# A change to a kernel

A Trainium2 kernel in raw Bass. Each change is traced through the code before it is run; then its result is given, and at the end why.

## The inputs

From the reference program:

~~~python
kernel_name = 'mk_macaron_d2_jaxref_r8_595ff7'
~~~

The reference program's inputs, by name, type and shape:

~~~text
L0_attn_x: float32 [4, 1024, 128]
L0_attn_Wq: float32 [128, 128]
L0_attn_Wk: float32 [128, 128]
L0_attn_Wv: float32 [128, 128]
L0_attn_Wo: float32 [128, 128]
L0_attn_norm_w: float32 [128]
L0_ffn_Wg: float32 [128, 8]
L0_ffn_W1: float32 [8, 128, 256]
L0_ffn_W2: float32 [8, 256, 128]
L1_attn_key_in: float32 [256, 4, 128]
L1_attn_value_in: float32 [256, 4, 128]
L1_attn_ln_g: float32 [128]
L1_attn_ln_b: float32 [128]
L1_attn_Wu: float32 [256, 128]
L1_attn_bu: float32 [256]
L1_attn_Wv: float32 [256, 128]
L1_attn_bv: float32 [256]
L1_attn_Wb: float32 [128, 128]
L1_attn_bb: float32 [128]
L1_attn_qqw: float32 [128]
L1_attn_qqb: float32 [128]
L1_attn_qkw: float32 [128]
L1_attn_qkb: float32 [128]
L1_attn_lqw: float32 [128]
L1_attn_lqb: float32 [128]
L1_attn_lkw: float32 [128]
L1_attn_lkb: float32 [128]
L1_attn_Wo: float32 [128, 256]
L1_attn_bo: float32 [128]
L1_attn_w_rel: float32 [127]
L1_ffn_Wr: float32 [8, 128]
L1_ffn_W1: float32 [8, 128, 512]
L1_ffn_b1: float32 [8, 512]
L1_ffn_W2: float32 [8, 512, 128]
L1_ffn_b2: float32 [8, 128]
~~~

## The kernel

This version passes the check below. Parts that the changes do not touch are left out, as marked.

~~~python
from contextlib import ExitStack
import concourse.bass as bass
from concourse import mybir
F32 = mybir.dt.float32
BF16 = mybir.dt.bfloat16
F16 = mybir.dt.float16
I32 = mybir.dt.int32
ALU = mybir.AluOpType
ACT = mybir.ActivationFunctionType
AX = mybir.AxisListType.X
ds = bass.ds
P = 128
# ... lines 13 to 23 left out
def program(nc, d, out):
# ... lines 25 to 36 left out
    with ctx:
# ... lines 38 to 126 left out
        BODY = 8
        AHEAD = 4
        YRING = 4
# ... lines 130 to 311 left out
        def ln_scalar(act, s, after=None):
# ... lines 313 to 356 left out
        gathered = [sem(f"gathered{k}") for k in range(BODY)]
# ... lines 358 to 363 left out
        GATHERED, YSTORED, BROUGHT = [[0] for k in range(BODY)], [[0] for r in range(YRING)], [0]
# ... lines 365 to 368 left out
        for name, k in (("moe0", 1), ("moe2", 1), ("moe3", 2), ("moe6", 2)):
# ... lines 370 to 375 left out
            for i in range(BODY):
                mine = [t for t in range(PAIRS[k]) if t % BODY == i]
                GATHERED[i].append(GATHERED[i][-1] + sum(16 * tiles_of(k, t) for t in mine if k == 2))
# ... lines 379 to 393 left out
        def moe(stage, ln, index, FC, w1, w2, wr, bias, top2, order, lg=None):
# ... lines 395 to 403 left out
            s.update(ln=ln, FC=FC, w1=w1, w2=w2, wr=wr, bias=bias, top2=top2, index=index, order=order, K=K, tiles=n)
            s["xdram"], s["ydram"] = xdram[stage], ydram[stage]
            s["layer"] = index
# ... lines 407 to 419 left out
        def moe_tensor(pe, s, weights=(), biases=False):
# ... lines 421 to 424 left out
            if biases:
# ... lines 426 to 471 left out
            def turn(t, c, k, js=(0, 1)):
# ... lines 473 to 475 left out
                else:
                    pe.wait_ge(gathered[k % BODY], GATHERED[k % BODY][s["index"]] + 32 * (c + k // BODY) + 16 * len(js))
# ... lines 478 to 598 left out
        def moe_vector(dve, s, early=None):
# ... lines 600 to 778 left out
            def finish(t, c, k):
                dve.wait_ge(*s.at("down", t + 1 + RINGS["down"]))
                turns = BODY // YRING * c + k // YRING
                if K == 1:
                    dve.wait_ge(scattered[k % YRING], SCATTERED[k % YRING][s["index"]] + 32 * turns)
                else:
                    dve.wait_ge(ystored[k % YRING], YSTORED[k % YRING][s["index"]] + 16 * turns)
# ... lines 786 to 808 left out
        def combine(dve, s, quad, next_stats):
            K, tiles = s["K"], s["order"][QUAD * quad:QUAD * (quad + 1)]
            gates = [small[:, 3, :], small[:, 4, :]]
            for k in range(K):
                for i, t in enumerate(tiles):
# ... lines 814 to 816 left out
                    else:
                        dve.wait_ge(brought[at % TOK], BROUGHT[s["index"]] + 16 * (at // TOK + 1))
# ... lines 819 to 847 left out
        def slots_sync(sp, s):
# ... lines 849 to 855 left out
            for r in range(YRING):
                sp.wait_ge(scattered[r], SCATTERED[r][s["index"] + 1])
# ... lines 858 to 880 left out
        def moe_pool(pool, s, meanwhile=None):
            if s["ln"] is not None:
                pool.wait_ge(*s.at("xrow", 16 * B))
            else:
                for i in range(2):
                    pool.wait_ge(l6[f"xrow{i}"], 16 * (NJ // 2))
            pool.wait_ge(*s.at("idx", 1))
            for t in range(s["pairs"]):
                if t >= AHEAD:
                    pool.wait_ge(*s.at("turned", t - AHEAD + 1))
                for j in range(tiles_of(s["K"], t)):
                    tile = 2 * t + j
                    nc.gpsimd.indirect_dma_start(
                        out=s["xs"][:, 2 * (t % BODY) + j], out_offset=None, in_=s["xdram"],
                        in_offset=bass.IndirectOffsetOnAxis(ap=token[:, tile:tile + 1], axis=0))\
                        .then_inc(gathered[t % BODY], 16)
            if meanwhile is not None:
                meanwhile(pool)
            for r in range(YRING):
                pool.wait_ge(ystored[r], YSTORED[r][s["index"] + 1])
        def slots_pool(pool, s, meanwhile=None):
# ... lines 902 to 917 left out
            for r in range(YRING):
                pool.wait_ge(scattered[r], SCATTERED[r][s["index"] + 1])
# ... lines 920 to 1120 left out
                    cur = ga["S"][:, i % 2] if i > 0 else ga["zero"]
                    dve.wait_ge(gl["update"], n + 1)
                    dve.wait_ge(gl["state"], n + 1)
                    nc.vector.tensor_tensor(ga["tmp"][:, i % 2], cur, bank[5][:, 0:P], ALU.subtract).then_inc(gl["dve"], 1)
                    dve.wait_ge(gl["dve"], n + 1)
                    dve.wait_ge(gl["st2"], n + 2)
                    nc.vector.tensor_scalar(ga["S"][:, (i + 1) % 2], ga["tmp"][:, i % 2], e2, e1, ALU.mult, ALU.mult)\
                        .then_inc(gl["state"], 1)
                for i in range(CH + 1):
                    if i < CH:
                        mask(i)
                    if i >= 1:
                        state(i - 1)
                    if i == CH or (last and i >= 4):
                        continue
                    half, k = 2 * b + 1 + i // 4, (1 + i // 4) % 2
                    if i % 4 == 0:
                        products(half, k, CH * b + i + 1)
                    elif i % 4 == 1:
                        inverses(half, k)
            products(0, 0, 1)
            inverses(0, 0)
            with dve.Fori(0, B - 1) as b:
                batch(b, False)
            batch(B - 1, True)
            ms, rs = nwt[:, S_VAL, :], nwt[:, S_RS, :]
            n = 0
            def done(ins):
                nonlocal n
                n += 1
                ins.then_inc(gl["rs"], 1)
                dve.wait_ge(gl["rs"], n)
            dve.wait_ge(gl["ycopied"], NT + 1)
            done(nc.vector.tensor_scalar(ms, ga["ss"][:], 1.0 / P, 1e-6, ALU.mult, ALU.add))
            newton(done, ms, *(nwt[:, i, :] for i in (S_T, S_Y, S_B)), rs)
            for g, (a, b) in enumerate(next_ln["groups"]):
                for t in range(a, b):
                    nc.vector.scalar_tensor_tensor(x[:, t, :], gy[:, t, :], rs[:, t:t + 1], x[:, t, :], ALU.mult, ALU.add)\
                        .then_inc(gl["add"], 1)
                for t in range(a, b):
                    dve.wait_ge(gl["add"], t + 1)
                    ln_stats(next_ln, [t])
                ln_moments(dve, next_ln, g)
        NJ = L // P
        au = sems("gau", "stat", "chain", "scal", "norm", "moved", "turned", "copied", "high", "low", "b", "bs", "uvp", "uv",
                  "qkp", "qkc", "dve", "z", "zt", "ztc", "o", "add", "rb", "sel", "rows")
        l6 = sems("logits6", "stat", "scal", "norm", "turned", "copied", "lg", "lgc", "hl", "xrow0", "xrow1")
        uv = arena[:, 0:4096].rearrange("p (k n f) -> p k n f", k=2, n=B)
        qk = arena[:, 4096:6144].rearrange("p (k n f) -> p k n f", k=2, n=B)
        bs = arena[:, 6144:7168].rearrange("p (k f) -> p k f", k=2)
        z = arena[:, 7168:9216].rearrange("p (k n f) -> p k n f", k=2, n=B)
        zT = arena[:, 9216:10240].rearrange("p (n c f) -> p n c f", n=B, c=2)
        junk = arena[:, 10240:11520].rearrange("p (a f) -> p a f", a=10)
        kern = sb("kern", [P, 4, 10])
        OFF = [0, 1, 3, 6]
        LAST = NJ - 1
        by_step = lambda ap: ap.rearrange("p (n j f) -> p j n f", n=B, f=P)
        x_step = x[:].rearrange("p (n j) f -> p j n f", n=B)
        step_tiles = lambda j: [NJ * n + j for n in range(B)]
        def gau_pool(pool):
            pool.wait_ge(ld["gau"], LD_GAU)
            for n in range(B):
                for i in range(2):
                    nc.gpsimd.tensor_scalar(rotqk[:, n, P * i:P * i + P], rot[:, n, :], cols[:, 3 + i:4 + i], 0.0,
                                            ALU.mult, ALU.add).then_inc(pr["gau"], 1)
                nc.gpsimd.tensor_copy(bias10[:, OFF[n]:OFF[n] + n + 1], wrel[:, 3 - n:4]).then_inc(pr["gau"], 1)
            nc.gpsimd.tensor_copy(wuvh[:], wuv).then_inc(pr["gau"], 1)
            pool.wait_ge(pr["gau"], 13)
            nc.gpsimd.tensor_tensor(wuvl[:], wuv, wuvh[:], ALU.subtract).then_inc(pr["gau"], 1)
        def gau_select(pool):
            nc.gpsimd.memset(rot_sel, 0.0).then_inc(au["sel"], 1)
            pool.wait_ge(au["sel"], 1)
            for i in range(2):
                nc.gpsimd.tensor_copy(rot_sel[:, i].rearrange("p (q f) -> p q f", q=3)[:, :, 0],
                                      cols[:, 5 + i:6 + i].to_broadcast([P, 3])).then_inc(au["sel"], 1)
        def gau_rows(pool):
            n = 0
            def done(ins):
                nonlocal n
                n += 1
# ... lines 1201 to 1206 stand in the diff
            done(nc.gpsimd.tensor_copy(rot_hi, rot_f))
            done(nc.gpsimd.tensor_copy(rot_rows[32:64], rot_hi[32:64]))
            done(nc.gpsimd.tensor_tensor(rot_f, rot_f, rot_hi, ALU.subtract))
            done(nc.gpsimd.tensor_copy(rot_rows[64:BR], rot_f[64:BR]))
        GAU_ROWS = 7
        def gau_bias(pe):
            pe.wait_ge(au["sel"], 3)
            for n in range(B):
                for i in range(2):
                    last = nc.tensor.matmul(bank[2 + n // 2][0:BR, 256 * (n % 2) + P * i:256 * (n % 2) + P * i + P],
                                            rot_sel[:, i, :], rot[:, n, :], start=True, stop=True)
            last.then_inc(au["rb"], 1)
        def gau_scalar_bias(act):
            act.wait_ge(au["rb"], 1)
            for i in range(2):
                nc.scalar.activation(rot_f[:, NMAX * i:NMAX * (i + 1)], bank[2 + i][0:BR, :], ACT.Copy).then_inc(au["rb"], 1)
        def rows6_pool(pool, j):
            x6 = xn[:].rearrange("p (n j) f -> p j n f", n=B)[:, j]
            pool.wait_ge(l6["norm"], B * (j + 1))
            if j >= 2:
                pool.wait_ge(l6[f"xrow{j % 2}"], 16 * (j // 2))
            nc.gpsimd.tensor_copy(x6hl[:, j % 2, :, 0:P], x6).then_inc(l6["hl"], 1)
            pool.wait_ge(l6["hl"], 2 * j + 1)
            nc.gpsimd.tensor_tensor(x6hl[:, j % 2, :, P:2 * P], x6, x6hl[:, j % 2, :, 0:P], ALU.subtract)\
                .then_inc(l6["hl"], 1)
        def gau_rows_pool(pool, s):
            for j in range(NJ):
                moe_bring(pool, s, j)
                if j >= 7:
                    rows6_pool(pool, j - 7)
            for j in range(NJ - 7, NJ):
                rows6_pool(pool, j)
        def rows6_sync(sp, s):
            for j in range(NJ):
                sp.wait_ge(l6["hl"], 2 * j + 2)
                sp.dma_start(s["xdram"].rearrange("(n j p) c -> j p n c", n=B, p=P)[j], x6hl[:, j % 2])\
                    .then_inc(l6[f"xrow{j % 2}"], 16)
        def gau_tensor(pe, router):
            pe.wait_ge(au["rows"], GAU_ROWS)
            def base(j):
                pe.wait_ge(au["copied"], j + 1)
                pe.wait_ge(au["high"], j + 1)
                if j >= 4:
                    pe.wait_ge(l6["lgc"], j - 3)
                nc.tensor.matmul(bank[0][:], wbT[:], by_step(xnT)[:, j], start=True, stop=True).then_inc(au["b"], 1)
            def values(j):
                pe.wait_ge(au["low"], j + 1)
                for n in range(B):
                    at = B * j + n
                    ps = bank[1 + n % 2][:]
                    tok = slice(P * j + L * n, P * j + L * n + P)
                    if at >= 2:
                        pe.wait_ge(au["uv"], at - 1)
                    nc.tensor.matmul(ps, ones_bf[0:BR, 0:P], uvrows[:], start=True, stop=False)
                    nc.tensor.matmul(ps, xh[:, tok], wuvh[:], start=False, stop=False)
                    nc.tensor.matmul(ps, xl[:, tok], wuvh[:], start=False, stop=False)
                    nc.tensor.matmul(ps, xh[:, tok], wuvl[:], start=False, stop=True).then_inc(au["uvp"], 1)
            def turn(j):
                pe.wait_ge(au["norm"], B * (j + 1))
                if j >= 1:
                    pe.wait_ge(au["bs"], j)
                for n in range(B):
                    last = nc.tensor.transpose(bank[0][:, P * n:P * n + P], x2n[:, j % 2, n], ident)
                last.then_inc(au["turned"], 1)
            def heads(j):
                pe.wait_ge(au["bs"], j + 1)
                for n in range(B):
                    if n % 2 == 0 and j >= 1:
                        pe.wait_ge(au["qkc"], 2 * (j - 1) + n // 2 + 1)
                    ps = bank[3 + n // 2][:, 256 * (n % 2):256 * (n % 2) + 256]
                    nc.tensor.matmul(ps, ones_bf[0:BR, 0:P], rot_rows[:, 2 * P * n:2 * P * (n + 1)], start=True, stop=False)
                    last = nc.tensor.matmul(ps, bs[:, j % 2, P * n:P * n + P], rotqk[:, n, :], start=False, stop=True)
                    if n % 2:
                        last.then_inc(au["qkp"], 1)
            def turn_z(j):
                pe.wait_ge(au["z"], j + 1)
                if j >= 1:
                    pe.wait_ge(au["ztc"], j)
                for n in range(B):
                    for c in range(2):
# ... lines 1287 to 1543 left out
                if moving:
                    step(S_RS)
                if mixing:
                    mixed_so_far()
                    term(2, 2)
                if moving:
                    moments_so_far()
                    moved(nc.vector.tensor_tensor(one(S_NB), one(S_NEG), one(S_RS), ALU.mult))
                    moved(nc.vector.tensor_tensor(one(S_NB + 1), one(S_NEG), one(S_RS + 1), ALU.mult))
                    moved(nc.vector.tensor_scalar(one(0), one(S_RS), 1.0, None, ALU.add))
                if mixing:
                    mixed(term(2, 3))
                if moving:
                    moments_so_far()
                    if five is not None:
                        nc.vector.memset(credit[:, 16:17], 0.0).then_inc(au["scal"], 1)
                    if six is not None:
                        nc.vector.memset(credit[:, 17:18], 0.0).then_inc(l6["scal"], 1)
                if mixing:
                    mixed_so_far()
                    mixed(term(3, 3))
                    mixed_so_far()
                    nc.vector.tensor_tensor(z[:, par], z[:, par], uv[:, par, :, EH:2 * EH], ALU.mult).then_inc(au["z"], 1)
                    dve.wait_ge(au["z"], j + 1)
            for j in range(-3, NJ + 1):
                five = j + 3 if j + 3 < NJ else None
                six = j - 1 if 0 <= j - 1 < NJ else None
                if five is not None:
                    combine(dve, s, five, stats5)
                if six is not None:
                    add(six)
                scales_and_heads(five, six, j + 1)
        W0 = dict(FC=FC0, w1=(w1h0, w1l0), w2=(w2h0, w2l0), wr=wr0[:], bias=False, top2=False)
        W1 = dict(FC=FC1, w1=(w1h1, w1l1), w2=(w2h1, w2l1), wr=wr1[:], bias=True, top2=True)
        in_order = list(range(NT))
        by_steps = [t for j in range(NJ) for t in step_tiles(j)]
        ln0 = layernorm(x, xn, [GROUP] * B, [(loaded[b], 16) for b in range(B)])
        moe0 = moe("moe0", ln0, 0, **W0, order=in_order)
        ln1 = layernorm(x, xn, [8, 24], halves=True)
        ln2 = layernorm(x, xn, [8, 8, 16])
        moe2 = moe("moe2", ln2, 1, **W0, order=in_order)
        ln3 = layernorm(x, xn, [8, 24])
        moe3 = moe("moe3", ln3, 2, **W1, order=by_steps)
        moe6 = moe("moe6", None, 3, **W1, order=in_order, lg=lg_row)
        moe6["ready"] = [(l6["lgc"], NJ)]
        stored = sem("stored")
        @block.sync
        def _(sp):
            load_sync(sp)
            fill_sync(sp, ln0)
            load_w2(sp)
            slots_sync(sp, moe0)
            slots_sync(sp, moe2)
            moe_rows_sync(sp, moe3)
            moe_sync(sp, moe3)
            rows6_sync(sp, moe6)
            moe_sync(sp, moe6)
            HALF_B = GROUP // 2
            for g in range(2 * B):
                sp.wait_ge(*moe6.at("comb", HALF_B * (g + 1)))
                sp.dma_start(out[g // 2].rearrange("(a p) n -> p a n", p=P)[:, HALF_B * (g % 2):HALF_B * (g % 2 + 1)],
                             x[:, HALF_B * g:HALF_B * (g + 1)]).then_inc(stored, 16)
            sp.wait_ge(stored, 16 * 2 * B)
        @block.gpsimd
        def _(pool):
            nc.gpsimd.memset(ones_bf[:], 1.0).then_inc(pr["pool"], 1)
            nc.gpsimd.memset(ones_f[:], 1.0).then_inc(pr["pool"], 1)
            nc.gpsimd.memset(eps[:], 0.5).then_inc(pr["pool"], 1)
            pool.wait_ge(ld["consts"], 32)
            nc.gpsimd.tensor_copy(ident_bf[:], ident).then_inc(pr["pool"], 1)
            pool.wait_ge(ld["w0"], LD_W0)
            pool.wait_ge(ld["w2"], 16 * E)
            nc.gpsimd.tensor_copy(w1h0[:], st_w1_0).then_inc(pr["w0h"], 1)
            nc.gpsimd.tensor_copy(w2h0[:], st_w2_0).then_inc(pr["w0h"], 1)
            pool.wait_ge(pr["w0h"], 2)
            nc.gpsimd.tensor_tensor(w1l0[:], st_w1_0, w1h0[:], ALU.subtract).then_inc(pr["w0l"], 1)
            nc.gpsimd.tensor_tensor(w2l0[:], st_w2_0, w2h0[:], ALU.subtract).then_inc(pr["w0l"], 1)
            slots_pool(pool, moe0, gau_pool)
            gla_pool(pool)
            rows_pool(pool)
# ... lines 1624 to 1631 stand in the diff
        @block.vector
        def _(dve):
            gla_credits(dve)
            for b in range(B):
                dve.wait_ge(loaded[b], 16)
                ln_stats(ln0, range(GROUP * b, GROUP * (b + 1)))
                ln_moments(dve, ln0, b)
            moe_vector(dve, moe0, split_low)
            combine_all(dve, moe0, ln1)
            dve.wait_ge(pr["gau"], 14)
            gla_vector(dve, ln2)
            dve.wait_ge(pr["rows"], ROWS_DONE)
            moe_vector(dve, moe2)
            combine_all(dve, moe2, ln3)
            moe_vector(dve, moe3)
            gau_vector(dve, moe3)
            moe_vector(dve, moe6)
            combine_all(dve, moe6)
        @block.scalar
        def _(act):
            act.wait_ge(pr["pool"], 4)
            ln_scalar(act, ln0)
            moe_scalar(act, moe0, split_high)
            warm(act, ACT.Silu)
            ln_scalar(act, ln1, gla_queries_scalar(act))
            gla_scalar(act, ln1)
            ln_scalar(act, ln2)
            moe_scalar(act, moe2)
            ln_scalar(act, ln3)
            gau_scalar_bias(act)
            moe_scalar(act, moe3)
            act.wait_ge(ld["gau"], LD_GAU)
            gau_scalar(act)
            moe_scalar(act, moe6)
        @block.tensor
        def _(pe):
            pe.wait_ge(ld["consts"], 32)
            moe_tensor(pe, moe0, [(pr["w0l"], 2)])
            ln_tensor(pe, ln1, gla_queries(pe, ln1))
            gla_tensor(pe, ln1)
            moe_tensor(pe, moe2)
# ... lines 1673 to 1679 stand in the diff
    import numpy as np
    import concourse.bacc as bacc
    from concourse.bass_utils import run_bass_kernel_spmd as run
    a = {k: np.asarray(v) for k, v in inputs.items()}
    c = np.ascontiguousarray
    f = np.float32
    k = np.arange(P)
    consts = np.zeros((P, C_END), f)
    consts[:, C_IDENT:C_IDENT + P] = np.eye(P, dtype=f)
    consts[:, C_NEGMASK:C_NEGMASK + P] = -(k[:, None] <= k[None, :]).astype(f)
    bits = lambda m, v=0x3f80: np.where(m, v, 0).astype(np.uint16)
    consts[:, C_STRICT:C_STRICT + P // 2] = bits(k[:, None] < k[None, :]).view(f)
    consts[:, C_BACK:C_BACK + P // 2] = bits(k[:, None] >= k[None, :], 0xbf80).view(f)
    consts[:, C_SAMEEXP:C_SAMEEXP + P // 2] = bits(k[:, None] % E == k[None, :] % E).view(f)
    consts[:, C_RANK:C_RANK + E] = (E - np.arange(E)).astype(f)[None]
    consts[:, C_RESET:C_RESET + 256] = (np.arange(256) % 32 != 0).astype(f)[None]
    consts[:, C_ROW] = k + a['L0_attn_x'].shape[0] * a['L0_attn_x'].shape[1] // 2 + 1
    half = P // 2
    inv = (f(10000.0) ** (-np.arange(half, dtype=f) / f(half))).astype(f)
    rot = np.zeros((P, 4, P), f)
    i = np.arange(half)
    for n in range(4):
        ang = (f(n) * inv).astype(f)
        s, co = np.sin(ang).astype(f), np.cos(ang).astype(f)
        rot[i, n, i] = co
        rot[i + half, n, i] = -s
        rot[i + half, n, i + half] = co
        rot[i, n, i + half] = s
    T = a['L0_attn_x'].shape[0] * a['L0_attn_x'].shape[1]
    NT = T // P
    PART = NT // 2
    tokens = P * np.arange(NT)[None] + k[:, None] - T // 2
    iotas = np.concatenate([np.broadcast_to(np.repeat(k, PART), (P, P * PART)), tokens, tokens + (tokens >= 0)], 1)
    iotas = np.ascontiguousarray(iotas.astype(np.float16)).view(np.uint16)
    uv = np.concatenate([a['L1_attn_bv'], a['L1_attn_bu']])
    tail = np.concatenate([a['L1_attn_bo'], uv])
    brows = np.concatenate([a['L1_ffn_b2'], np.zeros((E, tail.shape[0]), f)], 1)
    brows[0, -tail.shape[0]:] = tail
    b1T = a['L1_ffn_b1'].reshape(E, -1, P).transpose(2, 0, 1).reshape(P, -1)
    selector = np.zeros((3, 32, E, P), np.uint16)
    for e in range(E):
        selector[:, e, e] = 0x3f80
    selector = selector.reshape(96, E * P)
    centre = a['L1_attn_w_rel'].shape[0] // 2
    arrays = {
        "x": a['L0_attn_x'], "consts": consts, "wg": a['L0_ffn_Wg'], "w1_0": a['L0_ffn_W1'], "w2_0": a['L0_ffn_W2'],
        "wqT": a['L0_attn_Wq'].T, "wkT": a['L0_attn_Wk'].T, "wvT": a['L0_attn_Wv'].T, "woT": a['L0_attn_Wo'].T,
        "norm_w": a['L0_attn_norm_w'][:, None],
        "w1_1": a['L1_ffn_W1'], "w2_1": a['L1_ffn_W2'], "wrT": a['L1_ffn_Wr'].T,
        "brows": brows, "b1T": b1T, "selector": selector,
        "iotas": iotas, "starts": np.stack([2 * P * np.arange(NT + E), 8 ** (np.arange(NT + E) % 8), P * np.arange(NT + E)]).astype(f)[None],
        "wvT1": a['L1_attn_Wv'].T, "wuT": a['L1_attn_Wu'].T, "wbT": a['L1_attn_Wb'].T,
        "cols": np.stack([a['L1_attn_' + n] for n in ('ln_g', 'ln_b', 'bb', 'qqw', 'qkw', 'qqb', 'qkb')], 1),
        "rot": rot, "wo1": a['L1_attn_Wo'].T.reshape(2, P, P).transpose(1, 0, 2),
        "wrel": a['L1_attn_w_rel'][centre - 3:centre + 1],
    }
    nc = bacc.Bacc("TRN2", target_bir_lowering=False, num_devices=1)
    feed, d = {}, {}
    for name, v in arrays.items():
        v = c(v)
        feed[f"in_{name}"] = v
        d[name] = nc.dram_tensor(f"in_{name}", v.shape, mybir.dt.from_np(v.dtype), kind="ExternalInput").ap()
    shape = arrays["x"].shape
    out = nc.dram_tensor("out_x", shape, F32, kind="ExternalOutput").ap()
    program(nc, d, out)
    return run(nc, [feed], core_ids=[0]).results[0]["out_x"]
~~~

## The check

Each version is built for the chip and then run in the instruction-level simulator with its race detector on. The run must end, and the outputs must be finite and agree with the reference within bounds. A version can fail by a data race, a semaphore race, a deadlock, NaN or inf, wrong values, a read of memory that it has not written, or a refusal by the build. The simulator fills memory that was never written with NaN and refuses most reads of bytes that still belong to an earlier tile.

## Change 1, to the kernel above

~~~diff
--- before.py
+++ after.py
@@ -1201,6 +1201,8 @@
                 ins.then_inc(au["rows"], 1)
                 pool.wait_ge(au["rows"], n)
             pool.wait_ge(au["rb"], 3)
+            for k in range(BODY):
+                pool.wait_ge(gathered[k], GATHERED[k][moe3["index"] + 1])
             done(nc.gpsimd.tensor_copy(rot_hi, rot_f))
             done(nc.gpsimd.tensor_copy(rot_rows[0:32], rot_hi[0:32]))
             done(nc.gpsimd.tensor_tensor(rot_f, rot_f, rot_hi, ALU.subtract))
@@ -1624,8 +1626,7 @@
             slots_pool(pool, moe2)
             gau_select(pool)
             moe_rows_pool(pool, moe3)
-            gau_rows(pool)
-            moe_pool(pool, moe3)
+            moe_pool(pool, moe3, gau_rows)
             gau_rows_pool(pool, moe3)
             moe_pool(pool, moe6)
             moe_bring_all(pool, moe6)
@@ -1673,7 +1674,7 @@
             pe.wait_ge(pr["w1l"], 2 * PIECES)
             pe.wait_ge(ld["w1"], LD_W1)
             pe.wait_ge(pr["rows"], ROWS_DONE)
-            moe_tensor(pe, moe3, biases=True)
+            moe_tensor(pe, moe3, [(au["rb"], 3)], biases=True)
             gau_tensor(pe, wr1[:])
             moe_tensor(pe, moe6)
 def kernel(**inputs):
~~~

### Trace

1. The diff, in order.
   - Hunk 1, `gau_rows`: after `pool.wait_ge(au["rb"], 3)` it adds eight waits on `gathered[0..7]` at `GATHERED[k][moe3["index"] + 1]`, ahead of the copies that touch `rot_f`, `rot_hi` and `rot_rows`.
   - Hunk 2, GpSimd block: `gau_rows` moves from before `moe_pool(pool, moe3)` into its `meanwhile`.
   - Hunk 3, TensorE block: `moe_tensor` for moe3 receives `[(au["rb"], 3)]` as `weights`.

2. Are the name and index valid? `moe3` is assigned in `program` before the block bodies that call `gau_rows`, so the closure resolves. Its index is 2, so `GATHERED[k][3]` is read. Each list starts as `[0]` and gains one entry per stage (moe0, moe2, moe3, moe6), giving indices 0 to 4. Entry 3 is the total after moe3. The K=1 stages add 0, so it is moe3's own sum.

3. Can the new `gathered` waits be met? In `moe_pool` every pair issues `tiles_of(K, t)` gathers, each `.then_inc(gathered[t % BODY], 16)`. The table adds `16 * tiles_of(k, t)` for the same pairs. Pairs 0 to 3 need no turn. Pair 4 waits for `turned` 1, a middle pair 12 for 9, and the last for pairs-4. All gathers are issued before `meanwhile` is called, so none of them sits behind the new waits. The DMAs finish without the Pool queue, and the counts are reached exactly.

4. Can different increments meet such a wait? Two gathers of one pair share a semaphore, and the Trainium skill's DMA page warns that partial counts from concurrent DMAs mix. These waits ask for the full total of the stage, and the next stage's gathers come later on the same Pool program, after the waits. The value is reached only when every gather has landed.

5. Does the move form a cycle through `au["rows"]`? The printed waiter is `gau_tensor`, which begins after `moe_tensor(pe, moe3)`. The expert turns need `gathered`, already issued. `ystored` is waited for after `meanwhile` returns, and the y stores are not behind Pool in the printed code. No cycle appears there. The seven `done` calls still raise `rows` to 7 = `GAU_ROWS`.

6. What protection went with the old position? Before, Pool passed `rb` 3 before the first gather, so a TensorE turn that waits on `gathered` implied that ScalarE had finished reading banks 2 and 3. `gau_bias` writes `bank[2 + n // 2]`, and `gau_scalar_bias` reads `bank[2 + i]`. With the move, gathers no longer imply this. The PSUM page says engines sharing a bank and quadrant raise an error, so an order is needed. Hunk 3 supplies it if the `weights` waits stand before expert matmuls.

7. Can that wait block its own producer? `rb` reaches 3 from one increment by `gau_bias` on TensorE and two by ScalarE. No call of `gau_bias` is printed in the TensorE block. The call must therefore lie in omitted lines, plausibly under `if biases:`, since moe6 also has bias data but no `biases=True`. If the `weights` loop preceded it, TensorE would wait for itself. The position of that loop is left out. moe0's use, `(pr["w0l"], 2)`, concerns low-part expert weights needed only by expert products, which suits a later position. Printed lines show no self-wait.

8. ScalarE's side: `gau_scalar_bias(act)` follows `ln_scalar(act, ln3)` and precedes `moe_scalar(act, moe3)`. It does not depend on the moved Pool work, so both of its increments can arrive before expert work.

9. Do the moved copies overlap memory live in the expert phase? `rot_f` and `rot_hi` are used without `[:]`, so they look like views. Formerly they were consumed before any gather wrote `s["xs"]`. If `rot_f` lay in the `xs` ring or a hidden buffer, gathers or expert writes would now cross it. The declarations are left out, so this stays a risk. The new waits do order token reads and xs writes by the gathers before the Pool writes, though not other engines' traffic.

10. Are the operands legal and ordered? The seven Pool operations are unchanged, touch no PSUM, and each is followed by a wait on its completion count. This also covers the GPSIMD page's warning about cores running ahead.

11. Weighing: counts agree, the bank order through the gathers is replaced by the `rb` wait, and no printed cycle exists. The riskiest new access is the late read of `rot_f` during expert work. Pool's `rb` wait orders its producer, and `rows` orders its consumer. A hidden alias would make it a race, and an early `weights` loop a hang. The forecast is a pass with moderate confidence.

Verdict before the run: it passes the check (chance of passing: 62 in 100).

### Result

The version passed the check. It also gave the right result on a Trainium2 chip.

## Why change 1 passed

A near version failed with a data race:

~~~text
RaceCondition: Serialization hazard (Pool instruction with Q7 core 2 reading SBUF partitions 32-47 then Pool instruction with Q7 core 0 reading SBUF partitions 32-47): the earlier instruction completes at semaphore $126 >= 160 and engine Pool has only waited for $126 >= 128 when the current instruction issues; two Q7 cores both reading, or both writing, the same 16 SBUF partitions at the same time can corrupt data and hang the Pool engine (seen on trn2 hardware). Make the Pool engine wait for the earlier instruction's completion before it issues the current one.
Earlier instruction:
[cut]
~~~

From that version to this one:

~~~diff
--- before.py
+++ after.py
@@ -1202,4 +1202,6 @@
                 pool.wait_ge(au["rows"], n)
             pool.wait_ge(au["rb"], 3)
+            for k in range(BODY):
+                pool.wait_ge(gathered[k], GATHERED[k][moe3["index"] + 1])
             done(nc.gpsimd.tensor_copy(rot_hi, rot_f))
             done(nc.gpsimd.tensor_copy(rot_rows[0:32], rot_hi[0:32]))
~~~

The place most easily broken is on GpSimd itself. After the move, `gau_rows` follows the moe3 gathers `nc.gpsimd.indirect_dma_start(...)`, which GpSimd's Q7 cores process, and it contains `rot_rows[32:64], rot_hi[32:64]`. By the settled rule, cores are counted from an operand's start partition. A start-0 operand therefore has core 2 on partitions 32-47, while a start-32 operand has core 0 there.

The near version lacks the eight `gathered` waits and fails on exactly that overlap. The message does not name the pair. Likely the earlier instruction is a gather with `.then_inc(gathered[t % BODY], 16)` and the later one is the `rot_hi[32:64]` copy. `au["rows"]` only reaches 7, so it cannot be $126 at 160. Two gathers per pair give 32, so 128 is four pairs on one semaphore and 160 is the fifth. The 128 was likely known only through the `turned` waits, which stop `AHEAD` pairs back.

`pool.wait_ge(gathered[k], GATHERED[k][moe3["index"] + 1])` waits for each semaphore's full moe3 total, so no gather is open at the first copy. In the old order, the copies preceded all moe3 gathers, and `done` waited for each copy. The deciding rule comes from the message. For ScalarE's bank reads, the added `(au["rb"], 3)` on TensorE likely stands in for the order that the gathers gave before the move.

The trace in hindsight. The forecast was right, but the trace never reached the hazard that the new waits prevent. Steps 3 and 4 did show that those waits are reachable and that only the full totals meet them. Step 10 is false where it says of the per-copy completion waits "This also covers the GPSIMD page's warning about cores running ahead". Those waits cover copy to copy, not gather to copy, as the near run shows; here the eight `gathered` waits cover that. Steps 7 and 9 rested on left-out lines, namely the place of the `weights` loop and the declarations of `rot_f` and `rot_hi`. The pass settles that no hang arises from the former, and that the race detector finds no conflict through the latter.

To carry over. When GpSimd compute is moved behind indirect DMAs on the same engine, check that their full completion counts are waited for first if an operand starts at a partition other than 0, since different Q7 cores can then touch the same 16 partitions.
